# A change to a kernel

A Trainium2 kernel in raw Bass. Each change is traced through the code before it is run; then its result is given, and at the end why.

## The inputs

The reference program's inputs, by name, type and shape:

~~~text
x: float32 [4, 256, 256]
ctx_1024: float32 [4, 256, 128]
fside_BxSx2_0: float32 [4, 256, 2]
g_xattn: float32 [2]
g_ffn: float32 [2]
L0_xattn_in_proj_w: float32 [256, 128]
L0_xattn_conv_w: float32 [256, 1, 4]
L0_xattn_conv_b: float32 [256]
L0_xattn_x_proj_w: float32 [40, 256]
L0_xattn_dt_proj_w: float32 [256, 8]
L0_xattn_dt_proj_b: float32 [256]
L0_xattn_A_log: float32 [256, 16]
L0_xattn_D: float32 [256]
L0_ffn_gate_w: float32 [8, 256]
L0_ffn_gate_proj: float32 [8, 176, 256]
L0_ffn_up_proj: float32 [8, 176, 256]
L0_ffn_down_proj: float32 [8, 256, 176]
L1_xattn_Wq: float32 [256, 256]
L1_xattn_Wkv: float32 [128, 512]
L1_xattn_Wout: float32 [256, 256]
L1_xattn_bout: float32 [256]
L1_ffn_W_gate: float32 [16, 256]
L1_ffn_W_qkv: float32 [768, 256]
~~~

## The kernel

This version passes the check below. Parts that the changes do not touch are left out, as marked.

~~~python
from contextlib import ExitStack
import concourse.bass as bass
from concourse import mybir
F32 = mybir.dt.float32
BF16 = mybir.dt.bfloat16
I32 = mybir.dt.int32
ALU = mybir.AluOpType
ACT = mybir.ActivationFunctionType
AX = mybir.AxisListType
P = 128
B, L, C = 4, 256, 256
T = B * L // P
NT = B * L
# ... lines 14 to 16 left out
E, FD = 8, 176
NF = E * FD // P
H1, D1 = 32, 8
H2, D2 = 16, 16
# ... lines 21 to 27 left out
RING = 4
BCR = 3
UNITS = 2 * B
PAIRS = NS // 2
SCANS = B * PAIRS
# ... lines 33 to 35 left out
ROWS1 = 9 * D1
# ... lines 37 to 39 left out
def flamingo_program(nc, d, out):
    ctx = ExitStack()
    with ctx:
        def sb(name, shape, dt=F32):
            return ctx.enter_context(nc.sbuf_tensor(name, shape, dt))
        sems = {}
        def S(name):
            if name not in sems:
                sems[name] = ctx.enter_context(nc.semaphore(name))
            return sems[name]
# ... lines 50 to 59 left out
        tg = sb("tg", [P, 4])
# ... lines 61 to 67 left out
        ident = sb("ident", [P, P])
# ... lines 69 to 77 left out
        wqkv = heads_w[:, 0:6 * C].rearrange("p (k c) -> p k c", k=2)
        wout = heads_w[:, 6 * C:8 * C].rearrange("p (k c) -> p k c", k=2)
# ... lines 80 to 84 left out
        vaug = vflat[:, 0:T * H1 * V1].rearrange("p (t h e) -> p t h e", t=T, h=H1)
# ... lines 86 to 93 left out
        def at(o, shape, dt=F32, rows=P, row0=0):
            n = 1
            for s in shape:
                n *= s
            w = n if dt != BF16 else n // 2
            assert 0 <= o and o + w <= AREA
            a = area[row0:row0 + rows, o:o + w]
            if dt != F32:
                a = a.bitcast(dt)
            if len(shape) == 2:
                a = a.rearrange("p (a b) -> p a b", a=shape[0])
            elif len(shape) == 3:
                a = a.rearrange("p (a b c) -> p a b c", a=shape[0], b=shape[1])
            return a
        BCAT = 4 * 2048
        DBU = BCAT + BCR * 1024
        WEIGHTS = DBU + 2048
        DOWN = WEIGHTS + 2 * 2816
# ... lines 112 to 127 left out
        ctxT = at(o, [NT]); o += NT
# ... lines 129 to 144 left out
        gate_up_w = at(WEIGHTS, [4 * NF, P])
        downT = at(DOWN, [NF, C])
        hid = at(HID, [NF, 512])
        sg = at(0, [2, L]); ab = at(2 * L, [L])
        PAIR = 2 * 16 * 256 // 2
        slot_at = [BCAT, PAIR, WEIGHTS, 0]
# ... lines 151 to 162 stand in the diff
                return at(3 * L + L * f, [L])
            if q:
# ... lines 165 to 173 left out
        mrow = sb("mrow", [48, 2, 256], BF16)
        rec = sb("rec", [P, T, 16])
# ... lines 176 to 178 left out
        qr, osb, attn = k1T, k2T, xn
# ... lines 180 to 188 left out
        fin = sinT[:, 0:2 * C].rearrange("p (a b) -> p a b", a=2)
        psum = ctx.enter_context(nc.psum_tensor("psum", [P, 8, 512], F32))
        def bank(i, n=1):
            return psum[:, i:i + n, :].rearrange("p a b -> p (a b)")
        def state(i):
            return bank(2 * (i % 2), 2)
# ... lines 195 to 197 left out
        def batch_of(u):
            return 2 * (u // 4) + u % 2
# ... lines 200 to 218 stand in the diff
                return 4 * prob_of[s - 1] + 3 if s - 1 in prob_of else None
            return 4 * prob_of[s] + i // 2 - 1 if i % 2 == 0 and s in prob_of else None
        def half_at(s):
# ... lines 222 to 227 stand in the diff
            return 6 + (NF * q + NF - 1) % 2
        def tw_group(f):
            return f // 4
        tw_groups = [[f for f in range(NF) if f // 4 == n] for n in range(3)]
# ... lines 232 to 237 left out
        def _(sp):
            def load(dst, name, s):
                sp.dma_start(dst, d[name]).then_inc(S(s), 16)
# ... lines 241 to 251 left out
            for n, name in enumerate(("gateT", "upT")):
                for k in range(2):
                    sp.dma_start(gate_up_w.rearrange("p (f n k) c -> p f n k c", n=2, k=2)[:, :, n, k, :],
                                 d[name][:, k, :].rearrange("p (f c) -> p f c", f=NF)).then_inc(S("ld_moe"), 16)
# ... lines 256 to 259 left out
            def load_b(i):
# ... lines 261 to 263 left out
                if i >= BCR:
                    sp.wait_ge(S("dBu_ready"), i - BCR + 1)
                sp.dma_start(Bs[i % BCR], bcd[q][0, n:n + 2, :].unsqueeze(0).to_broadcast([P, 2, L]))\
                  .then_inc(S(f"b_slot{i % BCR}"), 16)
            def load_c(i):
                q, n = i // PAIRS, 2 * (i % PAIRS)
                if i >= BCR:
                    sp.wait_ge(S("prod_ready"), i - BCR + 1)
                sp.dma_start(Cs[i % BCR], bcd[q][1, n:n + 2, :].unsqueeze(0).to_broadcast([P, 2, L]))\
                  .then_inc(S(f"c_slot{i % BCR}"), 16)
# ... lines 274 to 280 stand in the diff
                for f in tw_groups[n]:
                    for e, p0, p1 in experts_of(f):
                        sp.dma_start(tw_tile(q, f)[p0:p1, :], twd[q][e].unsqueeze(0).to_broadcast([p1 - p0, L]))\
# ... lines 284 to 290 left out
            store_bc(0)
            for i in range(BCR):
# ... lines 293 to 306 stand in the diff
                q, n = (i - 15) // PAIRS, (i - 15) % PAIRS
                if i >= 15 and n < 3:
# ... lines 309 to 311 left out
                if i == SCANS - 1:
                    store_k(0)
                if i == 20:
                    sp.wait_ge(S("hid_ready"), NF)
                    sp.dma_start(bout[:, :], d["bout"].to_broadcast([P, C])).then_inc(S("ld_bout"), 16)
                    load(wq1[:, :, :], "wq1", "ld_late")
# ... lines 318 to 324 left out
            def load_k(u):
                k, b = 16 * half_of(u), batch_of(u)
                sp.dma_start(ks[u % RING][0:ROWS1, :, :],
                             kd.rearrange("h c a e t -> (c a e) h t")[:, k:k + 16, L * b:L * b + L])\
                  .then_inc(S(f"k_slot{u % RING}"), 16)
            def load_q(u):
                k, b = 16 * half_of(u), batch_of(u)
                for c in range(3):
                    sp.dma_start(qs[u % RING][24 * c:24 * c + 24, :, :],
                                 qd.rearrange("h a e t -> (a e) h t")[:, k:k + 16, L * b:L * b + L])\
                      .then_inc(S(f"q_slot{u % RING}"), 16)
            def first_k(u):
                sp.dma_start(ks[u][ROWS1:ROWS1 + 3, :, :], d["ones3"]).then_inc(S(f"k_slot{u}"), 16)
                load_k(u)
            def store_q(half, k):
                for c in range(3):
# ... lines 341 to 375 stand in the diff
                    sp.wait_ge(S("logit"), 16 * (u - LAG + 1))
                    load_k(u + LAG)
# ... lines 378 to 386 stand in the diff
                for k in range(2):
                    for c, name in enumerate(("q2_high", "q2_mid", "q2_low")):
# ... lines 389 to 392 left out
            def load_q2(b):
                rows_of = q2d.rearrange("h a e t -> (a e) h t")[:, :, L * b:L * b + L]
                for r, n in ((0, 48), (48, 48), (96, 32)):
                    sp.dma_start(qs2[b][r:r + n, :, :], rows_of[0:n]).then_inc(S(f"q_slot{b}"), 16)
# ... lines 397 to 405 stand in the diff
                    sp.wait_ge(S("lt"), 8 * (b + RING + 1))
                    load_q2(b)
                for b in (2 * half, 2 * half + 1):
                    load_m2(b)
            for t in range(T // 2):
                sp.wait_ge(S("fin_ready"), t + 1)
# ... lines 412 to 414 left out
        def _(pe):
# ... lines 416 to 421 left out
            def x_dbl(half):
                pe.wait_ge(S("u_ready"), 2 * half + 2)
                for k in range(2):
                    m = pe.matmul(psum[0:40, 4 + half, :].rearrange("p (b l) -> p b l", b=2), xproj[:, k, 64:104],
                                  uh[half][:, :, L * k:L * k + L], start=(k == 0), stop=(k == 1))
                m.then_inc(S("xdbl"), 1)
            def dt_pre(half):
                pe.wait_ge(S("xd_copied"), half + 1)
                for k in range(2):
                    pe.matmul(bank(6 + k), dtw[:, P * k:P * k + P], xd[32:40, half, :],
                              start=True, stop=True).then_inc(S("dtpre"), 1)
# ... lines 433 to 438 stand in the diff
                if j >= 2:
                    pe.wait_ge(S("aux_read"), j - 1)
                if j < 8:
                    k, c = j // 2 % 2, j % 2
                    m = pe.matmul(o, (wk1, wk2)[j // 4][:, P * k:P * k + P], ctxT[:, HT * c:HT * c + HT],
                                  start=True, stop=True)
# ... lines 445 to 460 stand in the diff
                for n in range(2):
                    m = pe.matmul(bank(y_bank(i // PAIRS)), ident[:, :], prod[i % 2][:, 512 * n:512 * n + 512],
                                  start=False, stop=(n == 1 and i % PAIRS == PAIRS - 1), skip_group_check=True)
                m.then_inc(S("y_sum"), 1)
            def add_input(q):
                for k in range(2):
                    pe.matmul(bank(y_bank(q))[:, L * k:L * k + L], diagD[:, k, :], u[q][:, k, :],
                              start=(k == 0), stop=False, skip_group_check=True)
            def turn_y(q):
                pe.wait_ge(S("y_gated"), q + 1)
                for t in range(2):
                    for k in range(2):
                        m = pe.transpose(psum[:, y_bank(q), C * t + P * k:C * t + P * k + P],
                                         yT[:, k, P * (2 * q + t):P * (2 * q + t) + P], ident[:, :])
                m.then_inc(S("y_turned"), 1)
            def turn_first(q):
                pe.wait_ge(S("x1"), q + 1)
                for k in range(2):
                    for t in range(2 * q, 2 * q + 2):
                        if k == 0:
                            pe.wait_ge(S("xn1"), t + 1)
                        m = pe.transpose(psum[:, y_bank(q), L * k + P * (t % 2):L * k + P * (t % 2) + P],
                                         xn[:, t, P * k:P * k + P], ident[:, :])
# ... lines 484 to 514 stand in the diff
                        pe.wait_ge(S(ready), t + 1)
                    m = pe.transpose(psum[:, at, P * (t % 4):P * (t % 4) + P], xn[:, t, P * k:P * k + P], ident[:, :])
                m.then_inc(S(turned), 1)
            def router(q):
                pe.wait_ge(S("n1_out"), q + 1)
                for t in range(2 * q, 2 * q + 2):
                    for k in range(2):
                        m = pe.matmul(psum[:, y_bank(q), E * (t % 2):E * (t % 2) + E], xnT[:, k, P * t:P * t + P],
                                      wg8[:, k, :], start=(k == 0), stop=(k == 1))
                m.then_inc(S("router"), 1)
            def turn_weights(q):
                pe.wait_ge(S("tw_ready"), q + 1)
                for t in range(2 * q, 2 * q + 2):
                    m = pe.transpose(psum[0:E, y_bank(q), L + P * (t % 2):L + P * (t % 2) + P], rl[:, t, :], ident[:, :])
# ... lines 529 to 534 stand in the diff
                    pe.wait_ge(S("x2"), q)
                for n in range(2):
                    for k in range(2):
                        m = pe.matmul(psum[:, 6 + g % 2, L * n:L * n + L], gate_up_w[:, 4 * f + 2 * n + k, :],
                                      xnT[:, k, L * q:L * q + L], start=(k == 0), stop=(k == 1))
                m.then_inc(S("gate_up"), 1)
# ... lines 541 to 546 stand in the diff
                    if f == 5 and q < 3:
                        (turn_y, turn_first)[t](q + 1)
# ... lines 549 to 551 left out
                    if t == 0:
                        pe.wait_ge(S("hid_ready"), NF * q + f + 1)
                    m = pe.matmul(psum[:, down_bank(q), C * t:C * t + C],
                                  hid[:, f, L * (q % 2) + P * t:L * (q % 2) + P * t + P], downT[:, f, :],
                                  start=(f == 0), stop=(f == NF - 1))
                if t:
                    m.then_inc(S("down"), 1)
            def maxima(n):
# ... lines 560 to 564 left out
                (maxima1(u, i, jj) if u < UNITS else maxima2(u - UNITS, i, jj)).then_inc(S("logit"), 1)
            def ready1(u):
                pe.wait_ge(S(f"k_slot{u % RING}"), 16 + 16 * (u // RING + 1))
                pe.wait_ge(S(f"q_slot{u % RING}"), 48 * (u // RING + 1))
            def maxima1(u, i, jj):
                qt, g = i // 4, i % 4
# ... lines 571 to 591 left out
            pe.wait_ge(S("ld_down"), 16)
# ... lines 593 to 622 left out
            pe.wait_ge(S("prod_ready"), SCANS)
            router(3)
            for f in range(NF):
                if f == TURN_W:
                    turn_weights(3)
                gate_up(3, f)
                if f < 2:
                    q_half(0, f, 1, 2 + f)
                if f >= MAX0:
                    for n in range(2 * (f - MAX0), 2 * (f - MAX0) + 2):
# ... lines 633 to 639 stand in the diff
                if G:
                    pe.wait_ge(S("o_copied"), G)
                for kt in range(2):
                    q0 = P * kt if u >= UNITS else 0
                    for j in range(4):
                        v = values1(G, kt, j) if u < UNITS else va2[:, 2 * (u - UNITS) + kt, :]
                        m = pe.matmul(psum[32 * j:32 * j + 32, 6, q0:256], v,
# ... lines 647 to 650 left out
            def turn_values(s, u, qt):
                pe.wait_ge(S("o_copied"), 4 * u + 4)
                pe.wait_ge(S("m_copied"), {9: 8, 10: 8 + qt, 12: 10, 13: 11, 14: 12, 15: 12}.get(s, s))
                if u or qt:
                    pe.wait_ge(S("o_norm"), 2 * u + qt)
                for g in range(4):
# ... lines 657 to 662 stand in the diff
                elif s == LAG + 1:
                    pe.wait_ge(S("q_out"), 8)
                else:
                    pe.wait_ge(S("o_norm"), {10: 15, 11: 16, 12: 18, 13: 20}.get(s, 2 * (s - LAG - 1)))
                if s == 7:
                    pe.wait_ge(S("a_out0"), 2)
                if s == 8:
                    pe.wait_ge(S("x3"), 2)
                if s == 11:
                    pe.wait_ge(S("a_out1"), 2)
                turn_m(u, 7)
# ... lines 674 to 695 left out
            def turn_keys(half, at):
                pe.wait_ge(S("kt_ready"), half + 1)
                for t in range(4):
                    pe.transpose(psum[:, at, P * t:P * t + P], kt[half][:, t, 0:P], ident[:, :])
                    m = pe.transpose(psum[0:19, at + 1, P * t:P * t + P], kt[half][:, t, P:P + 19], ident[:, :])
                m.then_inc(S("ks_turned"), 1)
            def side(s, i):
                half, p = side_place(s, i)
                if (s, i) in ((6, 6), (10, 5)):
                    pe.wait_ge(S("o_norm"), 8 * (half_at(s) + 1))
                    turn_half(half_at(s), 0, 7, None, "a_turned")
                if (s, i) in ((6, 7), (10, 6)):
# ... lines 708 to 713 stand in the diff
                if (s, i) == (7, 7):
                    pe.wait_ge(S("x3"), 1)
# ... lines 716 to 721 left out
                if p == 2:
                    pe.wait_ge(S("max"), 16 * (UNITS + 2 * half))
# ... lines 724 to 745 left out
                if 0 <= job < 6:
                    if job == 0:
                        pe.wait_ge(S("m_copied"), 2)
# ... lines 749 to 758 left out
            def probs1(u, g, kt, at):
                for j in range(4):
                    m = pe.matmul(psum[:, at + j // 2, 256 * (j % 2):256 * (j % 2) + 256],
                                  ks[u % RING][0:ROWS1 + 3, 4 * g + j, P * kt:P * kt + P],
                                  qs[u % RING][0:ROWS1 + 3, 4 * g + j, :], start=True, stop=True)
                return m
            def values1(G, kt, j):
# ... lines 766 to 772 stand in the diff
                n = P * (qt + 1)
                o = psum[:, jj, 0:2 * n]
                for j in range(2):
                    h = 4 * g + 2 * jj + j
                    pe.matmul(o[:, n * j:n * j + n], qs2[b][:, h, P * qt:P * qt + P],
# ... lines 778 to 794 left out
            for s in STEPS:
                now = prob_of.get(s)
                for i in range(8):
# ... lines 798 to 801 left out
                    if (s, i) in turn_at:
                        turn_maxima(s, turn_at[s, i])
                    if now is not None:
                        n = 8 * now + i
                        if i == 0:
                            pe.wait_ge(S(f"m_slot{now % RING}"), m_loaded(now))
                        if n >= 2:
                            pe.wait_ge(S("prob"), n - 1)
                        if now < UNITS:
                            m = probs1(now, i // 2, i % 2, 2 + 2 * (i % 2))
# ... lines 812 to 823 stand in the diff
            q, p2, count = qr[:, k, hs], tmpq_of[half][:, k, :], 3 * half
            def done(ins, c):
# ... lines 826 to 848 left out
        def _(act):
            chain = [0]
            def link(ins):
                chain[0] += 1
                ins.then_inc(S("act_chain"), 1)
                act.wait_ge(S("act_chain"), chain[0])
# ... lines 855 to 859 left out
            def turned_out(half, k, at):
                act.wait_ge(S("n2_turned"), 2 * half + k + 1)
                act.activation(xnT[:, k, 512 * half:512 * half + 512], bank(at), ACT.Copy).then_inc(S("n2_out"), 1)
            def q_out(half, n, k, at):
# ... lines 864 to 867 left out
                act.activation(dst, bank(at), ACT.Copy).then_inc(S("q_out"), 1)
            def m_out(u, at):
                act.wait_ge(S("m_turned"), u + 1)
                if u >= 2:
                    act.wait_ge(S(f"m_slot{(u - 2) % RING}"), m_loaded(u - 2))
                act.activation(mrow[:, u % 2, :], psum[0:48, at, 0:256], ACT.Copy).then_inc(S("m_copied"), 1)
            def load(dst, name, s):
                act.dma_start(dst, d[name]).then_inc(S(s), 16)
# ... lines 876 to 898 left out
            def xd_out(half):
                act.wait_ge(S("xdbl"), half + 1)
                act.activation(xd[:, half, :], psum[0:40, 4 + half, :], ACT.Copy).then_inc(S("xd_copied"), 1)
            def softplus_in(half, k, s):
                act.wait_ge(S("dtpre"), 2 * half + k + 1)
                pre = bank(6 + k).rearrange("p (b l) -> p b l", b=2)
                act.activation(s, pre, ACT.Abs, bias=dtb[:, k:k + 1]).then_inc(S("dtpre_read"), 1)
                act.activation(dth[half][:, :, L * k:L * k + L], pre, ACT.Relu, bias=dtb[:, k:k + 1])\
                   .then_inc(S("dtpre_read"), 1)
# ... lines 908 to 916 left out
            act.wait_ge(S("dtpre_read"), 4)
# ... lines 918 to 920 left out
            act.wait_ge(S("vaug_ones"), 1)
# ... lines 922 to 939 left out
            def decay(i):
                q, p = i // PAIRS, i % PAIRS
                if i % (2 * PAIRS) == 0:
                    act.wait_ge(S("w_ready"), q // 2 + 1)
                if i >= 2:
                    act.wait_ge(S("prod_ready"), i - 1)
                act.activation(state(i).rearrange("p (a l) -> p a l", l=L)[:, :, 0], consts[:, 0:4], ACT.Copy, scale=0.0)
                for n in range(2):
                    for k in range(2):
                        m = act.activation(bank(2 * (i % 2) + n)[:, L * k + 1:L * k + L], dt[q][:, k, 1:L], ACT.Exp,
                                           scale=negA[:, k, 2 * p + n:2 * p + n + 1])
                m.then_inc(S("dA_ready"), 1)
            def aux_out(j):
                o = bank(6 + j % 2)
                act.wait_ge(S("aux_done"), j + 1)
                cs = slice(512 * (j % 2), 512 * (j % 2) + 512)
                if j < 8:
                    m = act.activation((k1T, k2T)[j // 4][:, j // 2 % 2, cs], o, ACT.Copy)
                elif j < 10:
# ... lines 959 to 977 stand in the diff
                act.activation(ssp, ssp if n else esp, ACT.Copy, scale=scale, bias=add).then_inc(S("series_add"), 1)
            for i in range(PAIRS - 1):
                decay(i + 2)
# ... lines 981 to 985 left out
                if i == 2:
                    act.wait_ge(S("dtpre_read"), 8)
# ... lines 988 to 1013 left out
            def n1_out(q):
                act.wait_ge(S("n1_turned"), q + 1)
                act.activation(xnT[:, :, L * q:L * q + L], bank(y_bank(q)).rearrange("p (k t) -> p k t", k=2),
                               ACT.Copy).then_inc(S("n1_out"), 1)
            def second_weight(q):
                act.wait_ge(S("m_diff"), q + 1)
                hs = slice(2 * q, 2 * q + 2)
                act.activation(th[:, hs], wb[:, hs], ACT.Tanh, scale=0.5).then_inc(S("th_ready"), 1)
            def weights_out(q):
# ... lines 1023 to 1028 stand in the diff
                k, c = n % 2, n // 2
                act.wait_ge(S("k_sum"), n + 1)
                act.activation(parts[:, c, k, :], k1T[:, k, :], ACT.Copy).then_inc(S("k_parts"), 1)
            def step(q, f):
                g = NF * q + f
                act.wait_ge(S("gate_up"), g + 1)
                if g >= 2:
                    act.wait_ge(S("gu_done"), g - 1)
                gate = bank(6 + g % 2)[:, 0:L]
                if q < 3:
                    m = act.activation(sg[:, g % 2, :], gate, ACT.Tanh, scale=0.5)
                else:
# ... lines 1041 to 1057 stand in the diff
                act.preload_act_table_set(EXP_TANH)
                for f in range(NF):
                    if f == TURN_W:
# ... lines 1061 to 1064 left out
                    if f in unit_after and PAIRS * (q + 1) + unit_after[f] + 1 < SCANS:
                        i = PAIRS * (q + 1) + unit_after[f] + 1
                        decay(i)
# ... lines 1068 to 1107 left out
            m_out(0, 5)
            rstd_half(1)
            def gate_exp(half):
                act.wait_ge(S("gdiff"), half + 1)
                hs = slice(4 * half, 4 * half + 4)
                act.activation(gt[:, hs, :], gt[:, hs, :], ACT.Exp).then_inc(S("gexp"), 1)
            def keys_out(half, at):
# ... lines 1115 to 1121 stand in the diff
            def q2_high(half, k, at):
                if k == 0:
                    act.wait_ge(S("q_stored"), 96 * (half + 1))
                act.wait_ge(S("q2_proj"), 2 * half + k + 1)
                act.activation(parts[:, 0, k, 512 * half:512 * half + 512], bank(at), ACT.Copy)\
# ... lines 1127 to 1147 left out
            for s in STEPS:
                now = prob_of.get(s)
                for i in range(8):
                    if (s, i) in turn_at:
                        m_out(turn_at[s, i], 7)
                    if now is not None:
                        n, g, kt = 8 * now + i, 4 * now + i // 2, i % 2
                        act.wait_ge(S("lt"), n + 1)
                        if g >= 2:
                            act.wait_ge(S("o_sum"), g - 1)
                        wide = 512 - 256 * kt if now >= UNITS else 512
# ... lines 1159 to 1164 stand in the diff
                        if G >= 8 and G % 4 == 0:
                            act.wait_ge(S("o_turned"), 2 * (G // 4 - 1))
                        act.activation(osb[:, G // 4 % 2, 256 * (G % 4):256 * (G % 4) + 256], psum[:, 6, 0:256],
                                       ACT.Copy).then_inc(S("o_copied"), 1)
                    side(s, i)
        @block.gpsimd
        def _(pool):
            chain = [0]
            def link(ins):
                chain[0] += 1
                ins.then_inc(S("pool_chain"), 1)
# ... lines 1176 to 1181 stand in the diff
                for i in range(2):
                    last = pool.tensor_scalar(a4[:, :, s, :, i], pos, 10000.0 ** (-i / 2), 0.0, ALU.mult, ALU.add)
            link(last)
            for s in range(2):
                c8 = slice(4 * s, 4 * s + 4)
                last = pool.tensor_scalar(rnd[:, :, c8], ang[:, :, c8], 1.0 / 6.283185307179586,
                                          0.25 if s == 0 else 0.0, ALU.mult, ALU.add)
            link(last)
            link(pool.tensor_scalar(rnd, rnd, 1.0, ROUND, ALU.mult, ALU.add))
            link(pool.tensor_scalar(rnd, rnd, ROUND, 1.0, ALU.subtract, ALU.mult))
            for part in (TWO_PI_HI, TWO_PI_LO):
# ... lines 1193 to 1205 left out
            def feed(i):
# ... lines 1207 to 1210 left out
                pool.wait_ge(S(f"b_slot{i % BCR}"), 16 * (i // BCR + 1))
# ... lines 1212 to 1224 left out
            def rope_keys(i):
# ... lines 1226 to 1228 left out
                if n == 0:
                    pool.wait_ge(S("aux_read"), 14)
# ... lines 1231 to 1234 left out
                elif n < 6:
                    k = n - 4
                    pool.tensor_tensor(k1T[:, k, :], k1T[:, k, :], k2T[:, k, :], ALU.add).then_inc(S("k_sum"), 1)
# ... lines 1238 to 1316 left out
        def _(v):
            chain = [0]
            def link(ins):
                chain[0] += 1
                ins.then_inc(S("dve_chain"), 1)
                v.wait_ge(S("dve_chain"), chain[0])
# ... lines 1323 to 1339 left out
            link(m)
            for t in range(T):
# ... lines 1342 to 1347 stand in the diff
            link(v.scalar_tensor_tensor(s, s, -0.25, e, ALU.add, ALU.mult))
            link(v.scalar_tensor_tensor(s, s, 1.0 / 3.0, e, ALU.add, ALU.mult))
# ... lines 1350 to 1353 left out
            link(v.scalar_tensor_tensor(s, s, -0.5, e, ALU.add, ALU.mult))
            link(v.scalar_tensor_tensor(s, s, 1.0, e, ALU.add, ALU.mult))
            v.wait_ge(S("ln_ready"), 1)
            link(v.copy_predicated(wh[0], f0, s))
            link(v.tensor_tensor(dth[0], dth[0], wh[0], ALU.add))
# ... lines 1359 to 1361 left out
            v.tensor_tensor(dBu[0], w[0].unsqueeze(1).to_broadcast([P, 2, 2, L]),
                            Bs[0].unsqueeze(2).to_broadcast([P, 2, 2, L]), ALU.mult).then_inc(S("dBu_ready"), 1)
            def unit(i):
                v.wait_ge(S("dA_ready"), i + 1)
                v.wait_ge(S("dBu_ready"), i + 1)
                v.tensor_tensor_scan(state(i), state(i), dBu[i % 2].rearrange("p n k t -> p (n k t)"), 0.0, ALU.mult, ALU.add).then_inc(S("scanned"), 1)
                v.wait_ge(S("scanned"), i + 1)
                v.wait_ge(S(f"c_slot{i % BCR}"), 16 * (i // BCR + 1))
                if i >= 2:
                    v.wait_ge(S("y_sum"), i - 1)
# ... lines 1372 to 1375 left out
            def take_y(q):
                v.wait_ge(S("y_sum"), PAIRS * (q + 1))
# ... lines 1378 to 1380 left out
            def first_norm(q):
# ... lines 1382 to 1384 left out
                v.scalar_tensor_tensor(xs, bank(y_bank(q)), tg[:, 0:1], xs, ALU.mult, ALU.add).then_inc(S("x1"), 1)
# ... lines 1386 to 1392 left out
            def second_residual(q):
                xs = x[:, 2 * q:2 * q + 2, :].rearrange("p a b -> p (a b)")
                v.wait_ge(S("down"), q + 1)
                v.scalar_tensor_tensor(xs, bank(down_bank(q)), tg[:, 2:3], xs, ALU.mult, ALU.add).then_inc(S("x2"), 1)
# ... lines 1397 to 1426 left out
            def maxima(n):
                u, i, jj = n // 16, n % 16 // 2, n % 2
                qt, g = i // 4, i % 4
# ... lines 1430 to 1451 left out
            def weights_of_two(q):
# ... lines 1453 to 1455 left out
                part = 0.25 if q < 3 else 0.5
# ... lines 1457 to 1463 left out
            def gated(q, f):
# ... lines 1465 to 1470 left out
                if q < 3:
                    if g:
                        v.wait_ge(S("gu_done"), g)
                    v.scalar_tensor_tensor(ab, sg[:, g % 2, :], 1.0, gate, ALU.add, ALU.mult).then_inc(S("a_done"), 1)
# ... lines 1475 to 1532 left out
            def finish1(u, qt):
                t, k = 2 * batch_of(u) + qt, half_of(u)
                v.wait_ge(S("o_turned"), 2 * u + qt + 1)
                o = bank(7).rearrange("p (h e) -> p h e", e=32)
                link(v.reciprocal(rec[:, t, :], o[:, :, D1]))
                v.tensor_tensor(attn[:, t, P * k:P * k + P].rearrange("p (h e) -> p h e", e=D1), o[:, :, 0:D1],
                                rec[:, t, :].unsqueeze(2).to_broadcast([P, 16, D1]), ALU.mult)\
                 .then_inc(S("o_norm"), 1)
# ... lines 1541 to 1554 left out
            def q2_rest(half, k, at):
                hs = slice(512 * half, 512 * half + 512)
                v.wait_ge(S("q2_high"), 2 * half + k + 1)
                v.tensor_tensor(qr[:, k, hs], bank(at), parts[:, 0, k, hs], ALU.subtract).then_inc(S("q2_read"), 1)
# ... lines 1559 to 1569 left out
            def key_stack(half):
# ... lines 1571 to 1573 left out
                for c in range(3):
# ... lines 1575 to 1579 left out
                    for a in range(3):
                        r = D2 * (3 * c + a)
                        v.tensor_copy(kt[half][:, :, r:r + D2], src)
# ... lines 1583 to 1588 stand in the diff
                half, p = side_place(s, i)
                if (s, i) in ((7, 6), (7, 7)):
# ... lines 1591 to 1603 left out
                if p in (5, 6):
                    for n in range(2):
# ... lines 1606 to 1611 stand in the diff
                o = bank(7).rearrange("p (h e) -> p h e", e=32)
                link(v.reciprocal(rec[:, t, :], o[:, :, D2]))
                f = fin[:, t % 2, :]
                v.tensor_tensor(f.rearrange("p (h e) -> p h e", e=D2), o[:, :, 0:D2],
                                rec[:, t, :].unsqueeze(2).to_broadcast([P, H2, D2]), ALU.mult)\
                 .then_inc(S("o_norm"), 1)
                v.wait_ge(S("o_norm"), 2 * UNITS + t + 1)
# ... lines 1619 to 1629 stand in the diff
def kernel(**inputs):
    import ml_dtypes
# ... lines 1632 to 1637 left out
    def rows(w_t, k=2):
# ... lines 1639 to 1678 left out
        for part in range(3):
# ... lines 1680 to 1705 left out
~~~

## The check

Each version is built for the chip and then run in the instruction-level simulator with its race detector on. The run must end, and the outputs must be finite and agree with the reference within bounds. A version can fail by a data race, a semaphore race, a deadlock, NaN or inf, wrong values, a read of memory that it has not written, or a refusal by the build. The simulator fills memory that was never written with NaN and refuses most reads of bytes that still belong to an earlier tile.

## Change 1, to the kernel above

~~~diff
--- before.py
+++ after.py
@@ -151,12 +151,12 @@
         assert BCAT + PAIR <= WEIGHTS
         Pb = [at(WEIGHTS + PAIR + 1024 * n, [4 * 256]) for n in range(4)]
         assert WEIGHTS + PAIR + 4096 <= HID
-        qs = [at(n, [16, 256], BF16) for n in slot_at]
-        ks = [at(n + 2048, [16, 256], BF16) for n in slot_at]
+        qs = [at(n + 2048 * (s == 2), [16, 256], BF16) for s, n in enumerate(slot_at)]
+        ks = [at(n + 2048 * (s != 2), [16, 256], BF16) for s, n in enumerate(slot_at)]
         qs2 = [at(n, [H2, 256], BF16) for n in slot_at]
-        qx2 = [at(n + 2048, [H2, 256], BF16, rows=19) for n in slot_at]
+        qx2 = [at(n + 2048, [H2, 256], BF16, rows=ROWS1 + 3) for n in slot_at]
         ks2 = sb("ks2", [P, NT], BF16)
-        kx2 = sb("kx2", [19, NT], BF16)
+        kx2 = sb("kx2", [ROWS1 + 3, NT], BF16)
         twT = kx2[0:8, :].bitcast(F32)
         def tw_tile(q, f):
             if f < 5:
@@ -200,19 +200,22 @@
         def half_of(u):
             return u // 2 % 2
         def m_loaded(u):
-            return 48 * (u // RING + 1)
+            return 16 * (u // RING + 1)
         ctx_jobs_of = {2: (0,), 3: (1,), 4: (2, 3), 5: (4, 5), 6: (6, 7), 7: (8, 9)}
+        value_bank = (0, 6, 7, 4)
+        last_bank = ((7, 0), (1, 2))
         unit_after = {1: 2, 2: 3, 4: 4, 5: 5, 7: 6, 8: 7}
         maxima_at = {(v, i): range(16 * v + 2 * i, 16 * v + 2 * i + 2) for v in range(LAG, UNITS) for i in range(8)}
-        for v, s, i0, counts in ((8, 9, 4, (4,) * 4), (9, 10, 0, (2,) * 8), (10, 12, 3, (4,) * 4),
+        for v, s, i0, counts in ((8, 9, 5, (4,) * 4), (9, 10, 1, (2,) * 6 + (4,)), (10, 12, 3, (4,) * 4),
                                  (11, 13, 0, (6, 4, 4, 2))):
             for c in range(len(counts)):
                 n = 16 * v + sum(counts[:c])
-                maxima_at[s, i0 + c] = range(n, n + counts[c])
+                maxima_at[s + (i0 + c) // 8, (i0 + c) % 8] = range(n, n + counts[c])
         prob_of = {s: s - LAG for s in range(LAG, UNITS + LAG)}
         prob_of.update({11: 8, 12: 9, 13: 10, 14: 11})
         turn_at = {(v + 1, 1): v for v in range(1, UNITS)}
-        turn_at.update({(10, 4): 8, (11, 1): 9, (12, 7): 10, (13, 6): 11})
+        turn_at.update({(10, 4): 8, (11, 1): 9, (13, 6): 11})
+        turn_late = {(12, 7): 10}
         STEPS = range(LAG, 16)
         def value_at(s, i):
             if i == 0:
@@ -222,6 +225,8 @@
             return 0 if s < 8 else 1
         def side_place(s, i):
             return (0, 8 * (s - 8) + i - 1) if s < 11 else (1, 8 * (s - 11) + i)
+        def values_of(n):
+            return vaug[:, 2 * n:2 * n + 2, :, 0:D1]
         def y_bank(q):
             return 4 + q % 2
         def down_bank(q):
@@ -274,7 +279,8 @@
             def store_tw(q):
                 sp.wait_ge(S("twT_ready"), q + 1)
                 sp.dma_start(twd[q], twT[:, L * (q % 2):L * (q % 2) + L]).then_inc(S("tw_stored"), 16)
-                sp.wait_ge(S("tw_stored"), 16 * (q + 1))
+                if q < 3:
+                    sp.wait_ge(S("tw_stored"), 16 * (q + 1))
             def load_tw(q, n):
                 if q:
                     sp.wait_ge(S("hid_ready"), NF * q)
@@ -293,14 +299,18 @@
                 load_b(i)
                 load_c(i)
             load_b(BCR)
+            load_c(BCR)
             store_bc(1)
-            load(downT, "downT", "ld_down")
             late = ((rank8[:, :], "rank8"), (wg8[:, :, :], "wg8"), (rank16[:, :], "rank16"), (wg16[:, :, :], "wg16"),
                     (identb[:, :], "identb"),
                     (maskA[:, :, :], "maskA"), (maskB[:, :, :], "maskB"))
             for i in range(BCR + 1, SCANS):
                 load_b(i)
-                load_c(i - 1)
+                if i > BCR + 1:
+                    load_c(i - 1)
+                if i - BCR - 1 < NF:
+                    f = i - BCR - 1
+                    sp.dma_start(downT[:, f, :], d["downT"][:, f, :]).then_inc(S("ld_down"), 16)
                 for n in (2 * (i - BCR - 1), 2 * (i - BCR - 1) + 1):
                     if n < len(late):
                         load(*late[n], "ld_late")
@@ -341,35 +351,38 @@
                     sp.wait_ge(S(f"q_parts{k}"), 3 * half + c + 1)
                     sp.dma_start(qd[16 * k:16 * k + 16, c, :, 512 * half:512 * half + 512],
                                  parts[:, c, k, 512 * half:512 * half + 512]).then_inc(S("q_stored"), 16)
+            def q_stored(half, k):
                 sp.wait_ge(S("q_stored"), 48 * (2 * half + k + 1))
             def load_m(u):
                 sp.wait_ge(S("m_copied"), u + 1)
-                for c in range(3):
-                    sp.dma_start(qs[u % RING][ROWS1 + c:ROWS1 + 1 + c, :, :], mrow[16 * c:16 * c + 16, u % 2, :])\
-                      .then_inc(S(f"m_slot{u % RING}"), 16)
+                sp.dma_start(qs[u % RING][ROWS1:ROWS1 + 3, :, :], mrow[:, u % 2, :])\
+                  .then_inc(S(f"m_slot{u % RING}"), 16)
             sp.wait_ge(S("prod_ready"), SCANS)
             first_k(0)
+            store_q(0, 0)
+            q_stored(0, 0)
+            load_q(0)
             sp.wait_ge(S("y_gated"), 4)
             first_k(1)
-            store_q(0, 0)
-            load_q(0)
             load_q(1)
             store_tw(3)
+            store_q(0, 1)
+            sp.wait_ge(S("tw_stored"), 64)
             for n in range(3):
                 load_tw(3, n)
-            sp.wait_ge(S("y_sum"), SCANS)
-            load(wqkv, "wqkv", "ld_heads")
-            load(wout, "wout", "ld_heads")
-            store_q(0, 1)
             sp.wait_ge(S("gate_up"), 3 * NF + 4)
+            first_k(2)
+            q_stored(0, 1)
+            sp.wait_ge(S("gate_up"), 3 * NF + 8)
             load_q(2)
-            sp.wait_ge(S("gate_up"), 3 * NF + 8)
-            first_k(2)
             load_m(0)
             sp.wait_ge(S("hid_ready"), 4 * NF)
             first_k(3)
             load_q(3)
             load_m(1)
+            sp.wait_ge(S("y_sum"), SCANS)
+            load(wqkv, "wqkv", "ld_heads")
+            load(wout, "wout", "ld_heads")
             for u in range(LAG, UNITS):
                 if u + LAG < UNITS:
                     sp.wait_ge(S("lt"), 8 * (u - LAG + 1))
@@ -378,9 +391,11 @@
                     if u == LAG:
                         load_m(u)
                         store_q(1, 0)
+                        q_stored(1, 0)
                     load_q(u + LAG)
                     if u == LAG:
                         store_q(1, 1)
+                        q_stored(1, 1)
                 if u > LAG:
                     load_m(u)
             def store_q2(half):
@@ -397,9 +412,7 @@
                 sp.dma_start(qx2[b][0:16, :, :], rows_of[32:48]).then_inc(S(f"q_slot{b}"), 16)
             def load_m2(b):
                 sp.wait_ge(S("m_copied"), UNITS + b + 1)
-                for c in range(3):
-                    sp.dma_start(qx2[b][16 + c:17 + c, :, :], mrow[16 * c:16 * c + 16, b % 2, :])\
-                      .then_inc(S(f"m_slot{b}"), 16)
+                sp.dma_start(qx2[b][16:19, :, :], mrow[:, b % 2, :]).then_inc(S(f"m_slot{b}"), 16)
             for half in range(2):
                 store_q2(half)
                 for b in (2 * half, 2 * half + 1):
@@ -433,6 +446,17 @@
             pe.wait_ge(S("ld_small"), 16 * 8)
             x_dbl(0)
             dt_pre(0)
+            def ctx_values(n):
+                for t in range(2 * n, 2 * n + 2):
+                    m = pe.matmul(psum[:, value_bank[n], C * (t % 2):C * (t % 2) + C], ctxT[:, P * t:P * t + P], wv,
+                                  start=True, stop=True)
+                m.then_inc(S("values"), 1)
+            pe.wait_ge(S("ld_kv"), 16 * 6)
+            ctx_values(0)
+            pe.wait_ge(S("dtpre_read"), 4)
+            ctx_values(1)
+            ctx_values(2)
+            ctx_values(3)
             x_dbl(1)
             def ctx_job(j):
                 o = bank(6 + j % 2)
@@ -445,16 +469,11 @@
                 elif j < 10:
                     for t in range(4 * (j - 8), 4 * (j - 8) + 4):
                         m = pe.transpose(psum[0:8, 6 + j % 2, P * (t % 4):P * (t % 4) + P], trig[:, t, :], ident[:, :])
-                elif j < 14:
+                else:
                     if j == 10:
                         pe.wait_ge(S("aux_read"), 10)
                     c = j % 2
                     m = pe.matmul(o, ecs[:, (j - 10) // 2, :], csT[:, 512 * c:512 * c + 512], start=True, stop=True)
-                else:
-                    for t in range(2 * (j - 14), 2 * (j - 14) + 2):
-                        m = pe.matmul(psum[:, 6 + j % 2, C * (t % 2):C * (t % 2) + C],
-                                      ctxT[:, P * t:P * t + P],
-                                      wv, start=True, stop=True)
                 m.then_inc(S("aux_done"), 1)
             def add_state(i):
                 pe.wait_ge(S("prod_ready"), i + 1)
@@ -484,31 +503,28 @@
                 m.then_inc(S("n1_turned"), 1)
             pe.wait_ge(S("ld_kv"), 16 * 6)
             pe.wait_ge(S("diagD_ready"), 1)
+            pe.wait_ge(S("values_read"), 1)
             add_input(0)
             pe.wait_ge(S("trig_ready"), 1)
             for i in range(PAIRS):
                 if i >= 1:
                     add_state(i - 1)
                 if i == 1:
+                    pe.wait_ge(S("values_read"), 3)
                     dt_pre(1)
                 if i == 2:
                     pe.wait_ge(S("dtpre_read"), 8)
                 for j in ctx_jobs_of.get(i, ()):
                     ctx_job(j)
             add_state(PAIRS - 1)
-            for j in (10, 11):
-                ctx_job(j)
+            ctx_job(10)
             turn_y(0)
-            for j in (12, 13):
-                ctx_job(j)
+            ctx_job(11)
+            ctx_job(12)
             add_input(1)
-            for j in (14, 15):
-                ctx_job(j)
+            ctx_job(13)
             turn_first(0)
-            for j in (16, 17):
-                ctx_job(j)
             pe.wait_ge(S("ld_late"), 16 * 7)
-            pe.wait_ge(S("aux_read"), 18)
             def turn_half(half, k, at, ready="xn2", turned="n2_turned"):
                 for t in range(4 * half, 4 * half + 4):
                     if k == 0 and ready:
@@ -529,6 +545,8 @@
                 m.then_inc(S("tw_turned"), 1)
             def gate_up(q, f):
                 g = NF * q + f
+                if g == 0:
+                    pe.wait_ge(S("aux_read"), 14)
                 if g >= 2:
                     pe.wait_ge(S("gu_done"), g - 1)
                 if q and f == 1:
@@ -541,6 +559,8 @@
             def down(q, t):
                 if t == 0:
                     pe.wait_ge(S("gu_done"), NF * (q + 1))
+                    if q == 0:
+                        pe.wait_ge(S("ld_down"), 16 * NF)
                 for f in range(NF):
                     if q == 3 and 0 < f < 9:
                         early_maxima(15 + 8 * t + f)
@@ -633,7 +653,6 @@
                         early_maxima(n)
             for t in range(2):
                 down(3, t)
-            pe.wait_ge(S("ld_heads"), 32)
             def weighed_values(G):
                 u = G // 4
                 pe.wait_ge(S("prob"), 2 * G + 2)
@@ -657,6 +676,17 @@
                     m = pe.transpose(psum[:, 7, P * g:P * g + P], osb[:, u % 2, 256 * g + P * qt:256 * g + P * qt + P],
                                      ident[:, :])
                 m.then_inc(S("o_turned"), 1)
+            def turn_last(part):
+                g0, g1 = ((0, 3), (3, 4))[part]
+                pe.wait_ge(S("o_copied"), 4 * (UNITS + 3) + g1)
+                if part == 0:
+                    pe.wait_ge(S("o_norm"), 2 * UNITS + 6)
+                    pe.wait_ge(S("m_copied"), 12)
+                for qt in range(2):
+                    for g in range(g0, g1):
+                        m = pe.transpose(psum[:, last_bank[part][qt], P * (g - g0):P * (g - g0) + P],
+                                         osb[:, 1, 256 * g + P * qt:256 * g + P * qt + P], ident[:, :])
+                    m.then_inc(S("last_turned"), 1)
             def turn_maxima(s, u):
                 if s == LAG:
                     pe.wait_ge(S("x2"), 4)
@@ -708,6 +738,7 @@
                     pe.wait_ge(S(f"a_out{half_at(s)}"), 1)
                     turn_half(half_at(s), 1, 7, None, "a_turned")
                 if (s, i) == (7, 6):
+                    pe.wait_ge(S("ld_heads"), 32)
                     pe.wait_ge(S("o_norm"), 10)
                     pe.wait_ge(S("a_out0"), 2)
                     project(0, 0, 7)
@@ -766,7 +797,8 @@
                 h = (2 * batch_of(G // 4) + kt) * H1 + 16 * half_of(G // 4) + 4 * (G % 4) + j
                 return vflat[:, V1 * h:V1 * h + 32]
             def ready2(b):
-                pe.wait_ge(S("ks_out"), 2 * (b // 2) + 2)
+                pe.wait_ge(S("ks_out"), b // 2 + 1)
+                pe.wait_ge(S("kx_out"), b // 2 + 1)
                 pe.wait_ge(S(f"q_slot{b}"), 48 * (UNITS // RING) + 64)
             def maxima2(b, i, jj):
                 qt, g = i // 4, i % 4
@@ -812,12 +844,18 @@
                         else:
                             m = probs2(now - UNITS, i // 2, i % 2, 2 + 2 * (i % 2))
                         m.then_inc(S("lt"), 1)
+                    if (s, i) in turn_late:
+                        turn_maxima(s, turn_late[s, i])
                     for n in turns[ahead:]:
                         maxima(n)
                     if value_at(s, i) is not None:
                         weighed_values(value_at(s, i))
-                    if i in (2, 4) and s - 1 in prob_of:
+                    if i in (2, 4) and s - 1 in prob_of and s < 15:
                         turn_values(s, prob_of[s - 1], i // 2 - 1)
+                    if (s, i) == (14, 7):
+                        turn_last(0)
+                    if (s, i) == (15, 0):
+                        turn_last(1)
                     side(s, i)
         def rotate_step(eng, step, half, k, n):
             hs = slice(512 * half, 512 * half + 512)
@@ -959,19 +997,20 @@
                     if j == 8:
                         act.wait_ge(S("bc_stored"), 32)
                     m = act.activation(csT[:, cs], psum[0:8, 6 + j % 2, :], ACT.Copy)
-                elif j < 14:
+                else:
                     m = act.activation((cosT, sinT)[(j - 10) // 2][:, cs], o, ACT.Copy)
-                else:
-                    t = 2 * (j - 14)
-                    m = act.activation(vaug[:, t:t + 2, :, 0:D1], o.rearrange("p (t h e) -> p t h e", t=2, h=H1),
-                                       ACT.Copy)
                 m.then_inc(S("aux_read"), 1)
-            decay(0)
-            decay(1)
             act.wait_ge(S("ld_kv"), 16 * 6)
             for k in range(2):
                 m = act.activation(diagD[:, k, :], ident[:, :], ACT.Copy, scale=Dp[:, k:k + 1])
             m.then_inc(S("diagD_ready"), 1)
+            act.wait_ge(S("value0_read"), 1)
+            decay(0)
+            decay(1)
+            for n in (3, 1, 2):
+                act.wait_ge(S("values"), n + 1)
+                act.activation(values_of(n), bank(value_bank[n]).rearrange("p (t h e) -> p t h e", t=2, h=H1),
+                               ACT.Copy).then_inc(S("values_read"), 1)
             def series_add(n):
                 act.wait_ge(S("series"), n)
                 scale, add = ((0.2, -0.25), (1.0, 1.0 / 3.0), (1.0, -0.5), (1.0, 1.0))[n]
@@ -1023,6 +1062,8 @@
                 act.wait_ge(S("tw_turned"), q + 1)
                 if q >= 2:
                     act.wait_ge(S("tw_stored"), 16 * (q - 1))
+                if q == 0:
+                    act.wait_ge(S("kx_zero"), 1)
                 act.activation(twT[:, L * (q % 2):L * (q % 2) + L], psum[0:E, y_bank(q), L:2 * L], ACT.Copy)\
                    .then_inc(S("twT_ready"), 1)
             def key_cast(n):
@@ -1041,17 +1082,13 @@
                     m = act.activation(sg[:, g % 2, :], gate, ACT.Silu)
                 m.then_inc(S("silu_done"), 1)
             decay(PAIRS + 1)
-            for j in (10, 11):
-                aux_out(j)
-            for j in (12, 13):
-                aux_out(j)
+            aux_out(10)
+            aux_out(11)
             rstd_first(0)
             normalise(0)
-            for j in (14, 15):
-                aux_out(j)
+            aux_out(12)
             n1_out(0)
-            for j in (16, 17):
-                aux_out(j)
+            aux_out(13)
             series_add(2)
             decay(PAIRS + 2)
             for q in range(3):
@@ -1115,7 +1152,6 @@
                 act.wait_ge(S("ks_turned"), half + 1)
                 hs = slice(512 * half, 512 * half + 512)
                 act.activation(ks2[:, hs], bank(at), ACT.Copy).then_inc(S("ks_out"), 1)
-                act.activation(kx2[:, hs], psum[0:19, at + 1, :], ACT.Copy).then_inc(S("ks_out"), 1)
             def half_out(half, k, at, turned, done):
                 act.wait_ge(S(turned), 2 * half + k + 1)
                 act.activation(xnT[:, k, 512 * half:512 * half + 512], bank(at), ACT.Copy).then_inc(S(done), 1)
@@ -1159,6 +1195,8 @@
                         act.activation(Pb[2 * (g % 2) + kt][:, 0:2 * wide].rearrange("p (a b) -> p a b", a=2),
                                        psum[:, 2 + 2 * kt:4 + 2 * kt, 0:wide], ACT.Exp,
                                        scale=float(D1 if now < UNITS else D2) ** -0.5).then_inc(S("prob"), 1)
+                    if (s, i) in turn_late:
+                        m_out(turn_late[s, i], 7)
                     G = value_at(s, i)
                     if G is not None:
                         act.wait_ge(S("o_sum"), G + 1)
@@ -1176,6 +1214,7 @@
                 pool.wait_ge(S("pool_chain"), chain[0])
             pool.memset(small_c[:, :], SMALL)
             pool.memset(vflat[:, :], 1.0).then_inc(S("vaug_ones"), 1)
+            pool.memset(kx2[:, :], 0.0).then_inc(S("kx_zero"), 1)
             pool.wait_ge(S("ld_kv"), 16 * 6)
             a4 = ang.rearrange("p t (s a i) -> p t s a i", s=2, a=2)
             for s in range(2):
@@ -1342,6 +1381,10 @@
                 m = v.bn_aggr(mv[:, t, :], stats[:, t, :])
             m.then_inc(S("mv0"), 1)
             convolve(1, 1)
+            v.wait_ge(S("values"), 1)
+            v.wait_ge(S("vaug_ones"), 1)
+            v.tensor_copy(values_of(0), bank(value_bank[0]).rearrange("p (t h e) -> p t h e", t=2, h=H1))\
+             .then_inc(S("value0_read"), 1)
             e, s = e0, s0
             v.wait_ge(S("exp_ready"), 1)
             link(v.tensor_scalar(s, e, 0.2, None, ALU.mult))
@@ -1583,6 +1626,9 @@
                     if c < 2:
                         link(v.tensor_tensor(key, key, kb[:, hs, :], ALU.subtract))
                 v.memset(kt[half][:, :, 144:147], 1.0).then_inc(S("kt_ready"), 1)
+            def keys_rest(half, at):
+                v.wait_ge(S("ks_turned"), half + 1)
+                v.tensor_copy(kx2[0:19, 512 * half:512 * half + 512], psum[0:19, at + 1, :]).then_inc(S("kx_out"), 1)
             def side(s, i):
                 if (s, i) == (LAG, 7):
                     rotate(v, link, 1, 0)
@@ -1606,6 +1652,8 @@
                         keys_values(4 * half + 2 * (p - 5) + n, n)
                 if p == 7:
                     key_stack(half)
+                if p == 9:
+                    keys_rest(half, 0)
             def finish2(b, qt):
                 t = 2 * b + qt
                 v.wait_ge(S("o_turned"), 2 * UNITS + t + 1)
@@ -1619,11 +1667,29 @@
                 m = v.scalar_tensor_tensor(x[:, t, :], f, tg[:, 3:4], x[:, t, :], ALU.mult, ALU.add)
                 if t % 2:
                     m.then_inc(S("fin_ready"), 1)
+            def finish_last(part):
+                h0, h1 = ((0, 12), (12, 16))[part]
+                for qt in range(2):
+                    t = 6 + qt
+                    cs = slice(D2 * h0, D2 * h1)
+                    v.wait_ge(S("last_turned"), 2 * part + qt + 1)
+                    o = bank(last_bank[part][qt]).rearrange("p (h e) -> p h e", e=32)[:, 0:h1 - h0, :]
+                    link(v.reciprocal(rec[:, t, h0:h1], o[:, :, D2]))
+                    f = fin[:, t % 2, cs]
+                    link(v.tensor_tensor(f.rearrange("p (h e) -> p h e", e=D2), o[:, :, 0:D2],
+                                         rec[:, t, h0:h1].unsqueeze(2).to_broadcast([P, h1 - h0, D2]), ALU.mult))
+                    m = v.scalar_tensor_tensor(x[:, t, cs], f, tg[:, 3:4], x[:, t, cs], ALU.mult, ALU.add)
+                if part:
+                    m.then_inc(S("fin_ready"), 1)
             for s in STEPS:
                 for i in range(8):
                     for n in maxima_at.get((s, i), ()):
                         maxima(n)
-                    if i in (3, 5) and s - 1 in prob_of:
+                    if (s, i) == (14, 7):
+                        finish_last(0)
+                    if (s, i) == (15, 0):
+                        finish_last(1)
+                    if i in (3, 5) and s - 1 in prob_of and s < 15:
                         now, qt = prob_of[s - 1], (i - 3) // 2
                         (finish1(now, qt) if now < UNITS else finish2(now - UNITS, qt))
                     side(s, i)
~~~

### Trace

1. Hunks in order.
 - Slot 2 swaps `qs`/`ks`. `qx2` and `kx2` grow to 75 rows.
 - `m_loaded` becomes 16 per round. `maxima_at` and `turn_at` shift, and `turn_late`, `value_bank`, `last_bank`, `values_of` are new.
 - `store_tw(3)` loses its own wait.
 - SP: `load_c(BCR)` is hoisted, and `downT` goes from one DMA to one per f on `ld_down`.
 - SP: `q_stored` is split off, `load_m`/`load_m2` use one DMA each, and the prologue order and `ld_heads` move.
 - PE: `ctx_values` is early in banks 0, 6, 7, 4, and ctx jobs 14–17 are gone. `gate_up` waits for `aux_read` 14, `down` waits for `ld_down` 16*NF, and `turn_last` is new.
 - ACT: `values_of` copies, `kx_zero`, and `kx2` no longer written by `keys_out`.
 - Pool: memset of `kx2`.
 - DVE: `value0_read`, `keys_rest`, `finish_last`.

2. Slot 2. WEIGHTS holds `[4 * NF, P]`, NF = 11, so f = 0..3 fills words 0..2047 and f = 4..7 fills 2048..4095. `first_k(2)` now writes the first range after `gate_up` reaches 3*NF+4, and `load_q(2)` writes the second after 3*NF+8. Swap and waits agree. `qs2[2]` now lies over `ks[2]`, and `qx2[2]` over `qs[2]`. `load_q2(b)` waits `lt` 8*(b+5), which is every probability matmul of unit b+4, so both are free.

3. Could the taller `qx2` bring NaN from rows 19..74? They hold earlier k, q, maxima or `ones3` data of a 75-row slot, all finite. `kx2` rows 19..74 are zeroed by Pool and nothing writes them later. `weights_out(0)` waits `kx_zero` before `twT` lands in rows 0..7.

4. `load_m`: the source is 48 partitions of 256, the target 3 rows of [16, 256]. Partition 16c+h goes to row c, head h, as in the old three copies. Slot 0 counts 16 (u=0), 32 (u=4), 48 (`load_m2(0)`), and `m_loaded(8)` = 48. `m_out(10)` waits for slot 0 at 48 before rewriting `mrow[:, 0]`.

5. Early values. Bank 0: PE writes, `values` = 1, DVE copies after `vaug_ones`, and ACT `decay(0)` waits `value0_read`. Banks 6 and 7: `ctx_values(1)` follows `dtpre_read` 4. Bank 4: `dt_pre(0)` already waited `xd_copied` 1, so `x_dbl(0)` has been read. ACT copies in the order (3, 1, 2). Is `values_read` 1 enough for `add_input(0)` in bank 4? The first copy is n = 3, bank 4, so yes. `dt_pre(1)` waits 3, covering banks 6 and 7.

6. Context jobs 10–13. PE runs 10, `turn_y(0)`, 11, 12, `add_input(1)`, 13, `turn_first(0)`. ACT runs 10, 11, `normalise(0)`, 12, `n1_out(0)`, 13. Job 13 needs `aux_read` 12, reached by `aux_out(11)`. `n1_out(0)` needs `turn_first(0)`, which needs only `xn1`. No cycle appears. Banks 6 and 7 pass to `gate_up` through `aux_read` 14.

7. Schedule of maxima. v = 8 takes (9,5), (9,6), (9,7), (10,0), 16 in all. v = 9 takes (10,1)..(10,7), 6*2+4 = 16, before its turn at (11,1). `turn_late` places u = 10 at (12,7) after the probabilities on PE and after the exponent on ACT, in matching order. `turn_values(13, ...)` waits `m_copied` 11, which that copy supplies.

8. `keys_rest` reads bank 1 on DVE while ACT reads bank 0. `ready2` waits both `ks_out` and `kx_out` at b // 2 + 1. The `turn_keys` call is left out, so its bank argument is not visible.

9. `turn_last(0)` at (14,7): `o_copied` 47 comes from G = 46 at (14,6), and `o_norm` 22 from `finish2(2, 1)` at (14,5). Bank 0 is free through `m_copied` 12. `turn_last(1)`: bank 2 was last read by an exponent covered by the `prob` 96 wait of `weighed_values(47)`. `last_turned` takes 1, 2, 3, 4, and `finish_last` waits 2*part+qt+1. `fin_ready` gets its fourth increment from part 1. Each `fin` write is linked before its read.

10. SP order. `store_q(0, 1)` now precedes `load_tw(3, n)`. Could `q_parts1` depend on those tiles? `q_half(0, f, 1, ...)` runs at f < 2, but the rotation's place among the gated steps is left out, so this stays undecided. `q_stored` 48 is awaited before `store_q(0, 1)` issues, so that threshold is exact. `tw_stored` 64 is awaited before the loads. `ld_heads` 32 is awaited at (7,6), before the first projection shown.

11. `load_c(BCR)` needs `prod_ready` 1, which needs only C slot 0 and the first scan. The loop then skips `load_c(3)` at i = 4 and resumes with `load_c(4)` at i = 5, so nothing is doubled.

12. `ld_down`. Before, one `load(downT, "downT", "ld_down")` gave a total of 16. Now i = 4..14 issues f = 0..10, each `.then_inc(S("ld_down"), 16)`, total 176. `down(0, 0)` waits 16*11 = 176, which is exact and protects the data. Yet the printed PE line `pe.wait_ge(S("ld_down"), 16)` lies outside every hunk and stays.

13. What increments can meet that 16? PE has earlier waited `ld_late` 16*7. Late loads go out two per iteration, so the seventh leaves at i = 7, after f = 0, 1, 2, 3 were issued. SP never waits on `ld_down`; its gates between f values are `dBu_ready` and `prod_ready`. By the Trainium skill's DMA page, completion is not FIFO per issuing engine, and two DMAs in flight on one semaphore can fill an intermediate count together. So, unless an order closes it, 16 may come from f = 0, from f = 1, or from a mixture.

14. Is there an order closing it? Neither the `ld_late` wait nor any printed PE wait before this one is on `ld_down` itself. The printed waits on `ld_small` (128), `ld_kv` (96) and `ld_heads` (32) use whole totals. This one became an intermediate threshold.

15. The data stays safe because of the wait for 176, so no wrong value or data race follows from it. The remaining wait for 16 is ambiguous when several pieces are outstanding and nothing shows PE that one of them has landed, which a semaphore race check would report at that PE line, before `down(0)`. The undecided SP order in step 10 would be met later. The forecast is a semaphore race on `ld_down`, with some chance that the check tolerates the redundant wait.

Verdict before the run: it fails with a semaphore race (chance of passing: 36 in 100).

### Result

The version passed the check. It also gave the right result on a Trainium2 chip.

## Why change 1 passed

A near version failed with a data race:

~~~text
PsumBankConflict: PSUM bank conflict (core 0): PE WRITE(psum) and the earlier DVE READ(psum) both use PSUM bank 7, partitions 0-31, and nothing orders them: the earlier instruction is DVE instruction #660 and engine PE is only synchronized with DVE instructions through #657.
Prior Instruction I-6190 : DVE TensorTensor wait:S[dve_chain]>=127 out=[dt.float32@sinT_set:[[1024, 128], [1, 192]]] in=[dt.float32@psum_set+3584:[[4096, 128], [32, 12], [1, 16]], dt.float32@rec_set+96:[[128, 128], [1, 12], [0, 16]]] op=AluOpType.mult  update:S[dve_chain]++1
[cut]
~~~

From that version to this one:

~~~diff
--- before.py
+++ after.py
@@ -204,4 +204,5 @@
         ctx_jobs_of = {2: (0,), 3: (1,), 4: (2, 3), 5: (4, 5), 6: (6, 7), 7: (8, 9)}
         value_bank = (0, 6, 7, 4)
+        last_bank = ((7, 0), (1, 2))
         unit_after = {1: 2, 2: 3, 4: 4, 5: 5, 7: 6, 8: 7}
         maxima_at = {(v, i): range(16 * v + 2 * i, 16 * v + 2 * i + 2) for v in range(LAG, UNITS) for i in range(8)}
@@ -684,5 +685,5 @@
                 for qt in range(2):
                     for g in range(g0, g1):
-                        m = pe.transpose(psum[:, (7, 0)[qt], P * g:P * g + P],
+                        m = pe.transpose(psum[:, last_bank[part][qt], P * (g - g0):P * (g - g0) + P],
                                          osb[:, 1, 256 * g + P * qt:256 * g + P * qt + P], ident[:, :])
                     m.then_inc(S("last_turned"), 1)
@@ -1673,5 +1674,5 @@
                     cs = slice(D2 * h0, D2 * h1)
                     v.wait_ge(S("last_turned"), 2 * part + qt + 1)
-                    o = bank((7, 0)[qt]).rearrange("p (h e) -> p h e", e=32)[:, h0:h1, :]
+                    o = bank(last_bank[part][qt]).rearrange("p (h e) -> p h e", e=32)[:, 0:h1 - h0, :]
                     link(v.reciprocal(rec[:, t, h0:h1], o[:, :, D2]))
                     f = fin[:, t % 2, cs]
~~~

The riskiest place is the split tail: `turn_last(1)` transposes on PE while DVE may still be inside `finish_last(0)`. Between the two parts PE waits for `o_copied`, but for no DVE increment that marks part 0's bank reads as finished. What keeps it right is `last_bank = ((7, 0), (1, 2))`: part 1 writes banks 1 and 2, which `finish_last(0)` never reads.

The near version used `(7, 0)[qt]` in both parts. Its message shows this pair: the DVE read is a multiply over `[32, 12], [1, 16]`, the 12 heads of part 0, with `rec_set+96`, which is 16 * 6, so t = 6 and bank 7. The conflicting PE write is then likely part 1's g = 3 transpose. Its columns differ, but the Trainium skill's PSUM page makes the hazard one of bank and quadrant, not address.

The new banks are free. `pe.wait_ge(S("m_copied"), 12)` covers the maxima banks, and `weighed_values(47)`, issued before `turn_last(1)`, waits for `prob` 96, which covers the last exponent's read of bank 2. Part 0 itself enters bank 7 after `o_norm` 22, from `finish2(2, 1)`. The DVE side subtracts the same origin through `[:, 0:h1 - h0, :]`, matching `P * (g - g0)`.

The trace in hindsight. The forecast was wrong at step 15. Steps 13 and 14 are right about the count: `pe.wait_ge(S("ld_down"), 16)` became a partial threshold among eleven increments of 16. Step 15 then assumed that the checker reports this wait, and the pass contradicts that. The printed code shows that nothing relies on 16: `down` for q = 0 waits `16 * NF` = 176 before its matmuls read `downT`. The Trainium skill's warning on shared semaphores concerns consuming data on a partial count, which does not happen here. Why the checker is silent on the redundant wait is not shown by the output.

Step 6 says that `turn_first(0)` needs only `xn1`. That is false: it first waits for `x1`, which `first_norm(0)` increments on DVE. Its conclusion that no cycle appears agrees with the pass.

Step 9 checked the entry to banks 0 and 2 and the semaphore counts, but never asked whether part 1 could overwrite a bank that `finish_last(0)` still reads. Comparing the two rows of `last_bank` answers it, and that was the place where a near version broke.

To carry over. When a transpose and its evacuation are split into parts, check that each later part either uses PSUM banks the earlier readers do not touch or waits for those reads. When one load is split over a shared semaphore, check that no read relies on a leftover partial wait before the full count.
